# A change to a kernel

A Trainium2 kernel in raw Bass. Each change is traced through the code before it is run; then its result is given, and at the end why.

## The inputs

From the reference program:

~~~python
kernel_name = 'mk_gps_d1_gnn_r32_7a973b'
~~~

The reference program's inputs, by name, type and shape:

~~~text
x: float32 [3125, 256]
src: int32 [53125]
dst: int32 [53125]
L0_gnn_U: float32 [4, 256, 16]
L0_gnn_Dmat: float32 [256, 256]
L0_gnn_head_w: float32 [4]
L0_mix_w_qkv: float32 [256, 768]
L0_mix_b_qkv: float32 [768]
L0_mix_kln_g: float32 [32]
L0_mix_kln_b: float32 [32]
L0_mix_vln_g: float32 [32]
L0_mix_vln_b: float32 [32]
L0_mix_w1: float32 [256, 256]
L0_mix_b1: float32 [256]
L0_mix_w2: float32 [256, 256]
L0_mix_b2: float32 [256]
L0_ffn_router_w: float32 [8, 256]
L0_ffn_w1: float32 [8, 256, 256]
L0_ffn_b1: float32 [8, 256]
L0_ffn_w2: float32 [8, 256, 256]
L0_ffn_b2: float32 [8, 256]
~~~

## The kernel

This version passes the check below. Parts that the changes do not touch are left out, as marked.

~~~python
import concourse.bass as bass
from concourse import mybir
from contextlib import ExitStack
import numpy as np
F32 = mybir.dt.float32
BF16 = mybir.dt.bfloat16
I32 = mybir.dt.int32
ALU = mybir.AluOpType
ACT = mybir.ActivationFunctionType
AX = mybir.AxisListType
N, D, E = 3125, 256, 53125
P = 125
T = N // P
GT = 5
G = T // GT
EP = E // P
SIZES = (85, 85, 85, 75, 60, 35)
C = len(SIZES)
AT = [sum(SIZES[:c]) for c in range(C + 1)]
CE = max(SIZES)
# ... lines 21 to 26 left out
SW = KR + 2 * K
H, HC = 8, 32
X = 8
BIG = 1.0e38
OUT_OF_RANGE = 60000.0
LOGIT_SCALE = 1.0 / np.sqrt(np.float32(R))
# ... lines 33 to 38 stand in the diff
    def sb(name, shape, dt=F32):
        return ctx.enter_context(nc.sbuf_tensor(name, shape, dt))
    def sem(name):
        return ctx.enter_context(nc.semaphore(name))
# ... lines 43 to 48 stand in the diff
        edge_buf = sb("edge_buf", [128, 2, CE * SW])
        slot = [edge_buf[0:P, s, :].rearrange("p (j f) -> p j f", f=SW) for s in range(2)]
        small = sb("small", [128, 5 * CE * K])
        logit, dm, dl, rescale, weight = (small[0:P, n * CE * K:(n + 1) * CE * K].rearrange("p (j k) -> p j k", k=K)
                                          for n in range(5))
        xn_grad = sb("xn_grad", [128, 5 * D])
        xn = xn_grad[0:P, 0:3 * D].rearrange("p (b f) -> p b f", f=D)
        grad = xn_grad[0:P, 3 * D:5 * D].rearrange("p (b f) -> p b f", f=D)
        oh_t = [b.bitcast(BF16)[:, 0:HCE * T].rearrange("p (j a) -> p j a", a=T) for b in (xn_grad[0:P, :], small[0:P, :])]
        def small_part(at, shape):
            size = int(np.prod(shape[1:]))
            part = small[0:shape[0], at:at + size]
            if len(shape) == 3:
                part = part.rearrange("p (a b) -> p a b", b=shape[2])
            if len(shape) == 4:
                part = part.rearrange("p (a b c) -> p a b c", b=shape[2], c=shape[3])
            return part
        KA = KR + K
        cat = small_part(0, [P, 3, KA])
        car = small_part(3 * KA, [P, 2, KA])
        rows = small_part(5 * KA, [KA, 4, P + 1])
# ... lines 70 to 86 stand in the diff
        ident = sb("ident", [128, 128])
        eye2 = sb("eye2", [128, 2, D])
        tri = sb("tri", [P, P])
        iota_i = sb("iota_i", [128, 128], I32)
        iota_f = sb("iota_f", [128, 128], BF16)
        rank8_i = sb("rank8_i", [P, X], I32)
        rank8 = sb("rank8", [P, 1, X])
        ones = sb("ones", [P, 128])
# ... lines 95 to 102 left out
        wq = sb("wq", [128, 2, D])
        wkv = sb("wkv", [128, 2, 2 * D])
# ... lines 105 to 117 left out
        WqT = sb("WqT", [128, 2, D])
# ... lines 119 to 123 left out
        B_sb = sb("B_sb", [128, 2, D])
        bh_col = sb("bh_col", [128, 2])
        rw_in = sb("rw_in", [X, D])
# ... lines 127 to 134 stand in the diff
        rstd = sb("rstd", [P, T, 1])
        ss = sb("ss", [P, 3, 2 * H])
        src_i = sb("src_i", [P, EP], I32)
        dst_i = sb("dst_i", [P, EP], I32)
        dst_f = sb("dst_f", [P, EP])
        quo_i = sb("quo_i", [P, EP], I32)
        quo_f = sb("quo_f", [P, EP])
        rem_f = sb("rem_f", [P, EP])
# ... lines 143 to 145 left out
        same = sb("same", [P, EP, 1])
# ... lines 147 to 163 left out
        part_row_i = sb("part_row_i", [P, 1], I32)
        z_first = sb("z_first", [P, KR])
        z_last = sb("z_last", [P, KR])
        s_last = sb("s_last", [P, SW])
        loc = sb("loc", [P, SW])
        ew_r = sb("ew_r", [P, 4, K])
# ... lines 170 to 177 stand in the diff
        near_clear = sem("near_clear")
        u_in, gnn_in, mix_in, moe_in = sem("u_in"), sem("gnn_in"), sem("mix_in"), sem("moe_in")
        const_pool, const_ready = sem("const_pool"), sem("const_ready")
        zero_ready, zero_stored = sem("zero_ready"), sem("zero_stored")
        vch, ach, pch = sem("vector_chain"), sem("scalar_chain"), sem("pool_chain")
        stat_ready, root_ready = sem("stat_ready"), sem("root_ready")
        rstd_ready = sem("rstd_ready")
        xn_ready, xn_turned, xT_ready = sem("xn_ready"), sem("xn_turned"), sem("xT_ready")
# ... lines 186 to 189 left out
        zd_in = [sem(f"zd_in{c}") for c in range(C)]
        zd_free = sem("zd_free")
        zs_in = [sem(f"zs_in{c}") for c in range(C)]
# ... lines 193 to 195 left out
        state_stored = [sem(f"state_stored{c}") for c in range(C)]
# ... lines 197 to 201 left out
        base_ready = sem("base_ready")
        up_done, h_ready, down_done, y_used = sem("up_done"), sem("h_ready"), sem("down_done"), sem("y_used")
# ... lines 204 to 207 left out
        loc_ready = sem("loc_ready")
        agg_in = [sem(f"agg_in{g}") for g in range(G)]
        agg_ready, agg_turned, aggT_ready = sem("agg_ready"), sem("agg_turned"), sem("aggT_ready")
# ... lines 211 to 220 stand in the diff
            count_ = [0]
            def link(ins, wait=True):
                count_[0] += 1
                ins.then_inc(s, 1)
# ... lines 225 to 232 stand in the diff
        dst_v = dst.rearrange("(p j) -> p j", j=EP)
        def two(w):
            return w.rearrange("(c p) f -> p c f", p=128)
        @block.sync
        def _(sp):
            for g in range(G):
                sp.dma_start(acc[:, g * GT:(g + 1) * GT, :], x_v[:, g * GT:(g + 1) * GT, :]).then_inc(x_in[g], 16)
# ... lines 240 to 242 left out
            sp.dma_start(dst_i[:], dst_v).then_inc(dst_in, 16)
            sp.dma_start(src_i[:], src.rearrange("(p j) -> p j", j=EP)).then_inc(src_in, 16)
            sp.wait_ge(near_clear, 2)
            sp.dma_start(prev_last[1:P, :], dst_v[0:P - 1, EP - 1:EP], allow_slow_non_contiguous=True).then_inc(near_in, 16)
            sp.dma_start(next_first[0:P - 1, :], dst_v[1:P, 0:1], allow_slow_non_contiguous=True).then_inc(near_in, 16)
            sp.wait_ge(zero_ready, 1)
            for c in range(EP // CE):
                sp.dma_start(zd_v[:, c * CE * KR:(c + 1) * CE * KR], zd_buf[0:P, :]).then_inc(zero_stored, 16)
            for g in range(G):
                sp.wait_ge(zu_ready, (g + 1) * GT)
                sp.dma_start(zu_v[:, g * GT:(g + 1) * GT, :], zu_sb[:, g * GT:(g + 1) * GT, :]).then_inc(zu_stored, 16)
            sp.wait_ge(zd_scattered, 16 * T)
            def store_states(c):
                sp.wait_ge(state_ready, c + 1)
                sp.dma_start(st_v[:, AT[c] * SW:AT[c + 1] * SW], edge_buf[0:P, c % 2, 0:SIZES[c] * SW]).then_inc(state_stored[c], 16)
            for c in range(C):
                if c:
                    sp.wait_ge(zd_free, c)
                sp.dma_start(zd_buf[0:P, 0:SIZES[c] * KR], zd_v[:, AT[c] * KR:AT[c + 1] * KR]).then_inc(zd_in[c], 16)
# ... lines 262 to 279 stand in the diff
        def _(pool):
            link = chain(pool, pch)
            gp = nc.gpsimd
            gp.memset(prev_last[:], -1).then_inc(near_clear, 1)
            gp.memset(next_first[:], -1).then_inc(near_clear, 1)
            link(gp.memset(ident[:], 0.0), False)
            link(gp.memset(tri[:], 1.0))
            gp.affine_select(out=ident[:], in_=ident[:], compare_op=ALU.not_equal, fill=1.0, base=0,
                             pattern=[[-1, 128]], channel_multiplier=1).then_inc(const_pool, 1)
            gp.affine_select(out=tri[:], in_=tri[:], compare_op=ALU.is_gt, fill=0.0, base=0,
# ... lines 290 to 295 stand in the diff
                for j in range(SIZES[c]):
                    gp.indirect_dma_start(
                        out=slot[c % 2][:, j, 0:KR], out_offset=None, in_=zu_dram,
                        in_offset=bass.IndirectOffsetOnAxis(ap=src_i[:, AT[c] + j:AT[c] + j + 1], axis=0)
# ... lines 300 to 302 left out
            pool.wait_ge(zu_stored, 16 * G)
            gp.indirect_dma_start(out=z_first[:], out_offset=None, in_=zu_dram,
                                  in_offset=bass.IndirectOffsetOnAxis(ap=dst_i[:, 0:1], axis=0)).then_inc(zfirst_in, 16)
# ... lines 306 to 308 left out
            for t in range(T):
                gp.indirect_dma_start(
                    out=zd_dram, out_offset=bass.IndirectOffsetOnAxis(ap=start_row[:, t:t + 1], axis=0),
                    in_=zu_sb[:, t, :], in_offset=None, bounds_check=E - 1, oob_is_err=False).then_inc(zd_scattered, 16)
            pool.wait_ge(hot_used, HCH)
            gather(1)
            for c in range(2, C):
                pool.wait_ge(state_stored[c - 2], 16)
                gather(c)
            for c in range(C):
                pool.wait_ge(state_stored[c], 16)
            pool.wait_ge(fix_rows, 1)
            pool.wait_ge(loc_ready, 1)
            gp.indirect_dma_start(out=s_last[:], out_offset=None, in_=st_dram,
                                  in_offset=bass.IndirectOffsetOnAxis(ap=fix_row_i[:, 0:1], axis=0)).then_inc(fix_in, 16)
            pool.wait_ge(fix_rows, 2)
            gp.indirect_dma_start(
                out=st_dram, out_offset=bass.IndirectOffsetOnAxis(ap=fix_row_i[:, 1:2], axis=0),
                in_=s_last[:], in_offset=None, bounds_check=E - 1, oob_is_err=False).then_inc(fix_out, 16)
            pool.wait_ge(fix_out, 16)
            pool.wait_ge(zd_scattered, 16 * T)
# ... lines 330 to 335 stand in the diff
            def layernorm_roots(n):
                act.wait_ge(stat_ready, n + 1)
                sc.activation(sd[:, (n % G) * GT:(n % G + 1) * GT, :], mv[:, (n % G) * GT:(n % G + 1) * GT, 1:2], ACT.Sqrt).then_inc(root_ready, 1)
            def evict_zu(t):
                act.wait_ge(zu_done, t + 1)
                sc.activation(zu_sb[:, t, :], bank[2 + t % 2][0:P, 0:KR], ACT.Copy).then_inc(zu_ready, 1)
            layernorm_roots(0)
            for t in range(T):
                if t % GT == 0 and t // GT + 1 < G:
                    layernorm_roots(t // GT + 1)
                act.wait_ge(xn_turned, t + 1)
                sc.activation(xT[:, :, t * P:(t + 1) * P],
                              bank[t % 2][:, 0:2 * P].rearrange("p (c n) -> p c n", c=2), ACT.Copy).then_inc(xT_ready, 1)
# ... lines 349 to 351 left out
            for h in range(K):
                act.dma_start(hw_own[h * R:(h + 1) * R, :], head_w[h:h + 1].rearrange("(a b) -> a b", a=1).to_broadcast([R, 1])).then_inc(gnn_in, 16)
            act.dma_start(hw_all[:], head_w.rearrange("(a k) -> a k", a=1).to_broadcast([KR, K])).then_inc(gnn_in, 16)
            act.dma_start(D_sb[:], two(Dmat)).then_inc(gnn_in, 16)
            act.dma_start(wqkv[:], two(w_qkv)).then_inc(mix_in, 16)
# ... lines 357 to 360 left out
            for row, v in ((gk_row, kln_g), (bk_row, kln_b)):
                act.dma_start(row[:, 0, :], v.rearrange("(a f) -> a f", a=1).to_broadcast([128, HC])).then_inc(mix_in, 16)
# ... lines 363 to 365 left out
            act.dma_start(w1_sb[:], two(w1)).then_inc(mix_in, 16)
            act.dma_start(w2_sb[:], two(w2)).then_inc(mix_in, 16)
            act.dma_start(b2_row[:], b2.rearrange("(a f) -> a f", a=1)).then_inc(mix_in, 16)
            for m in range(2):
# ... lines 370 to 376 stand in the diff
            def edge_exps(c):
                act.wait_ge(exp_in, 2 * c + 1)
                sc.activation(weight[:, 0:SIZES[c], :], dl[:, 0:SIZES[c], :], ACT.Exp, scale=LOGIT_SCALE).then_inc(exp_done, 1)
                act.wait_ge(exp_in, 2 * c + 2)
                sc.activation(rescale[:, 0:SIZES[c], :], dm[:, 0:SIZES[c], :], ACT.Exp, scale=LOGIT_SCALE).then_inc(exp_done, 1)
            def kv_root(t):
                act.wait_ge(var_ready, t + 1)
                sc.activation(ss[:, t % 3, :], ss[:, t % 3, :], ACT.Sqrt).then_inc(std_ready, 1)
            for t in range(T):
# ... lines 386 to 390 left out
                sc.activation(sq[:, t % 2, :], bank[t % 3][0:P, :], ACT.Square).then_inc(sq_ready, 1)
# ... lines 392 to 394 left out
            for g in range(G):
                if g >= 2:
                    edge_exps(g + 1)
                for q in range(4):
# ... lines 399 to 401 left out
                    sc.activation(hT[:, g % 2, m, o:o + w], bank[q][:, 0:w], ACT.Gelu, bias=bh_col[:, m:m + 1]).then_inc(h_ready, 1)
            for n in range(4):
# ... lines 404 to 408 left out
                sc.activation(buf, buf, ACT.Exp, scale=LOGIT_SCALE).then_inc(cexp_done, 1)
            for t in range(T):
# ... lines 411 to 413 left out
                sc.activation(aggT[:, t % 2, :], bank[t % 2][0:KR, 0:P], ACT.Copy).then_inc(aggT_ready, 1)
            for g in range(G):
                layernorm_roots(G + g)
            for t in range(T):
                act.wait_ge(xn2_turned, t + 1)
                sc.activation(xT[:, :, t * P:(t + 1) * P],
# ... lines 420 to 440 stand in the diff
            tr = nc.tensor.transpose
            pe.wait_ge(const_pool, 2)
            pe.wait_ge(u_in, 32)
# ... lines 444 to 450 left out
            for t in range(T):
# ... lines 452 to 456 left out
                last.then_inc(xn_turned, 1)
# ... lines 458 to 471 left out
            mm(bank[4][0:P, 0:T], zero_b[:, :], zero_b[:, 0:T], start=False, stop=True).then_inc(hot_used, 1)
            pe.wait_ge(tot_ready, 1)
            mm(bank[4][0:P, T:T + 1], tri[:, :], incl[:, T - 1:T], start=True, stop=True).then_inc(base_done, 1)
# ... lines 475 to 486 left out
            for c in range(2):
                last = mm(bank[5][0:KR, 0:D], U_sb[:, c, :], M_sb[:, c, :], start=c == 0, stop=c == 1)
            last.then_inc(prep_pe, 1)
            pe.wait_ge(prep_dve, 4)
            for g in range(2):
# ... lines 492 to 498 stand in the diff
            pe.wait_ge(prep_dve, 6)
            def kvt(t):
# ... lines 501 to 507 left out
                mm(bank[6][:, 0:D], ones[:, :], khv[:, t % 2, 0:D], start=t == 0, stop=t == T - 1).then_inc(kvt_step, 1)
            for t in range(T):
# ... lines 510 to 513 left out
                mm(bank[t % 3][0:P, :], ones[0:1, 0:P], bkv_row[:, :], start=False, stop=True).then_inc(kv_done, 1)
# ... lines 515 to 540 left out
            def mix_down(g):
                pe.wait_ge(h_ready, (g + 1) * 4)
                for u in range(GT):
# ... lines 544 to 548 left out
                    mm(bank[4 + y % 4][0:P, 0:D], ones[0:1, 0:P], b2_row[:, :], start=False, stop=True).then_inc(down_done, 1)
# ... lines 550 to 568 left out
            def grad_agg(t):
                pe.wait_ge(aggT_ready, t + 1)
                mm(bank[4 + t % 4][0:P, 0:D], aggT[:, t % 2, :], UM_sb[:, :], start=False, stop=True).then_inc(ssa_done, 1)
# ... lines 572 to 574 left out
            for t in range(T):
                pe.wait_ge(agg_ready, t // GT + 1)
                if t >= 2:
                    pe.wait_ge(aggT_ready, t - 1)
                tr(bank[t % 2][0:KR, 0:P], agg[:, t, 0:KR], ident[0:P, 0:P]).then_inc(agg_turned, 1)
# ... lines 580 to 584 left out
            def route(t):
                pe.wait_ge(xT2_ready, t + 1)
                for c in range(2):
                    last = mm(bank[6][0:P, t * X:(t + 1) * X], xT[:, c, t * P:(t + 1) * P], rwT[:, c, :], start=c == 0, stop=c == 1)
                last.then_inc(logit_done, 1)
            pe.wait_ge(grad_ready, T)
            for t in range(T):
                pe.wait_ge(xn2_ready, t + 1)
# ... lines 593 to 646 stand in the diff
            link = chain(dve, vch)
            def layernorm_stats(g, n):
                for u in range(GT):
                    link(v.bn_stats(stats[:, g * GT + u, :], acc[:, g * GT + u, :]), u == GT - 1)
                for u in range(GT):
                    link(v.bn_aggr(mv[:, g * GT + u, :], stats[:, g * GT + u, :]), u == GT - 1)
                part = mv[:, g * GT:(g + 1) * GT, 1:2]
# ... lines 654 to 657 left out
            def normalise(t, ready, turned):
                if t >= 3:
                    dve.wait_ge(turned, t - 2)
                v.tensor_scalar(xn[:, t % 3, :], acc[:, t, :], mv[:, t, 0:1], rstd[:, t, :], ALU.subtract, ALU.mult).then_inc(ready, 1)
            dve.wait_ge(x_in[0], 16)
            layernorm_stats(0, 0)
            for g in range(G):
# ... lines 665 to 668 left out
                for u in range(GT):
                    t = g * GT + u
                    normalise(t, xn_ready, xn_turned)
            def add_normalised(ready, n, normalised):
                dve.wait_ge(normalised, T)
                link(v.tensor_tensor(mv[:, :, 0:1], mv[:, :, 0:1], rstd[:], ALU.mult))
                link(v.tensor_scalar(rstd[:], rstd[:], 1.0, None, ALU.add))
# ... lines 676 to 687 stand in the diff
            v.memset(KVT[:], 0.0).then_inc(const_ready, 1)
            dve.wait_ge(dst_in, 16)
            dve.wait_ge(near_in, 32)
            link(v.tensor_copy(dst_f[:], dst_i[:]))
            link(v.tensor_scalar(quo_i[:], dst_f[:], 1.0 / T, -(T - 1) / 2.0 / T, ALU.mult, ALU.add))
            link(v.tensor_copy(quo_f[:], quo_i[:]))
            for lim, op, sign in ((-0.5, ALU.is_lt, -1.0), (T - 0.5, ALU.is_gt, 1.0)):
# ... lines 695 to 700 left out
            dve.wait_ge(xn_turned, T)
            for c in range(HCH):
# ... lines 703 to 708 left out
                v.tensor_tensor(oh_t[c % 2], rem_b[:, c * HCE:(c + 1) * HCE, :].to_broadcast([P, HCE, T]),
                                iota_f[0:P, 0:T].rearrange("p (a b) -> p a b", a=1).to_broadcast([P, HCE, T]), ALU.is_equal).then_inc(hot_ready, 1)
# ... lines 711 to 783 left out
            v.tensor_copy(rwT[:], bank[7][:, 0:2 * X].rearrange("p (c f) -> p c f", c=2)).then_inc(prep_dve, 1)
            v.tensor_copy(eb1_col[:], bank[7][:, 32:32 + 2 * X]).then_inc(prep_dve, 1)
# ... lines 786 to 880 left out
            v.tensor_scalar(B_sb[:], bank[7][:, :].rearrange("p (c f) -> p c f", c=2), 1.0 / N, None, ALU.mult).then_inc(prep_dve, 1)
# ... lines 882 to 885 left out
            for c in range(3, C):
                fill_rows(c)
                edge_chunk(c)
                for t in range(MIX_AT[c - 3], MIX_AT[c - 2]):
                    dve.wait_ge(down_done, t + 1)
                    v.tensor_tensor(acc[:, t, :], acc[:, t, :], bank[4 + t % 4][0:P, 0:D], ALU.add).then_inc(y_used, 1)
# ... lines 892 to 906 left out
            v.tensor_tensor(rows[:, 0, 0:P], rows[:, 0, 0:P], mx[:, 1:P + 1], ALU.subtract).then_inc(cexp_in, 2)
# ... lines 908 to 923 left out
            v.tensor_tensor(lm, lm, nm, ALU.subtract).then_inc(cexp_in, 2)
# ... lines 925 to 930 left out
            def normalise_sums(g):
                dve.wait_ge(agg_in[g], 16 * GT)
# ... lines 933 to 937 left out
                v.tensor_tensor(a4, a4, rden[:, ts].rearrange("p t (k a) -> p t k a", a=1).to_broadcast([P, GT, K, R]), ALU.mult).then_inc(agg_ready, 1)
            normalise_sums(0)
            for t in range(T):
# ... lines 941 to 945 left out
                link(v.tensor_tensor(acc[:, t, :], grad[:, t % 2, :], acc[:, t, :], ALU.add), t % GT == GT - 1)
                if t % GT == GT - 1:
                    layernorm_stats(t // GT, 0)
            for g in range(G):
# ... lines 950 to 962 stand in the diff
            dve.wait_ge(pexp_done, 1)
            link(v.tensor_reduce(den[:, :, 0], pr[:], AX.X, ALU.add))
# ... lines 965 to 996 stand in the diff
def kernel(**inputs):
    import concourse.bacc as bacc
    from concourse.bass_utils import run_bass_kernel_spmd
# ... lines 1000 to 1009 left out
~~~

## The check

Each version is built for the chip and then run in the instruction-level simulator with its race detector on. The run must end, and the outputs must be finite and agree with the reference within bounds. A version can fail by a data race, a semaphore race, a deadlock, NaN or inf, wrong values, a read of memory that it has not written, or a refusal by the build. The simulator fills memory that was never written with NaN and refuses most reads of bytes that still belong to an earlier tile. The race detector takes semaphore waits and drains, with what follows from them, as order. Queue order serves between TensorE's matmuls and transposes, except in the row-tile case below; on another engine it does not order a compute instruction's write after an earlier compute instruction's read, whatever the distance. It also counts as data races, when nothing orders them, two engines on one PSUM bank and 32-partition quadrant, reads included; two matmuls from different row tiles of one tiling mode into one bank and quadrant; and two Pool instructions in which different Q7 cores both read or both write the same 16 partitions, the cores being counted from each operand's start partition. A wait on an engine's compute instruction covers its earlier compute instructions. Most reads of SBUF or PSUM bytes last written under another tensor's name are refused, padding included.

## Change 1, to the kernel above

~~~diff
--- before.py
+++ after.py
@@ -33,6 +33,11 @@
 EPS = 1e-5
 COLS = GT * P
 HALF = ((0, 313), (313, 312))
+TOP = 2
+M = TOP * T
+ST = (TOP * N + X * 127) // 128
+PIECE = 10
+RING = 4
 def build(nc, x, src, dst, U, Dmat, head_w, w_qkv, b_qkv, kln_g, kln_b, vln_g, vln_b,
           w1, b1, w2, b2, router_w, ew1, eb1, ew2, eb2, out):
     ctx = ExitStack()
@@ -43,6 +48,8 @@
     with ctx:
         zu_dram = nc.dram_tensor("zu_table", (N, KR), F32).ap()
         zd_dram = nc.dram_tensor("zd_rows", (E, KR), F32).ap()
+        xn2_dram = nc.dram_tensor("xn2_table", (N, D), F32).ap()
+        y_dram = nc.dram_tensor("expert_rows", (TOP * N, D), F32).ap()
         st_dram = nc.dram_tensor("edge_states", (E, SW), F32).ap()
         acc = sb("acc", [P, T, D])
         xT = sb("xT", [128, 2, N])
@@ -70,17 +77,29 @@
         moe_at = 5 * KA + 4 * (P + 1)
         lg = small_part(moe_at, [P, T, X])
         pr = small_part(moe_at + T * X, [P, T, X])
-        oh = small_part(moe_at + 2 * T * X, [P, 2, T, X])
+        oh = small_part(moe_at + 2 * T * X, [P, X, M])
         zd_buf = sb("zd_buf", [128, CE * KR])
         oh_i = [b.bitcast(BF16)[:, 0:HCE * P].rearrange("p (j a) -> p j a", a=P)
                 for b in (edge_buf[0:P, 1, :], zd_buf[0:P, :])]
         zd = zd_buf[0:P, :].rearrange("p (j f) -> p j f", f=KR)
-        ew = zd_buf[:, 0:2 * 4 * D].rearrange("p (s w c f) -> p s w c f", s=2, w=2, c=2)
+        edge_flat = edge_buf[:, :, :].rearrange("p s f -> p (s f)")
+        xn2 = edge_flat[0:P, 0:T * D].rearrange("p (t f) -> p t f", f=D)
+        ew1_sb = edge_flat[:, T * D:T * D + X * 2 * D].rearrange("p (e c f) -> p e c f", c=2, f=D)
+        ew2_sb = zd_buf[:, 0:X * 2 * D].rearrange("p (e c f) -> p e c f", c=2, f=D)
+        y_ring = zd_buf[:, X * 2 * D:X * 2 * D + RING * D].rearrange("p (s f) -> p s f", f=D)
+        xT_flat = xT[:, :, :].rearrange("p c n -> p (c n)")
+        back = [b.rearrange("p (k t f) -> p k t f", k=TOP, f=D)
+                for b in [edge_flat[0:P, g * TOP * GT * D:(g + 1) * TOP * GT * D] for g in range(G - 1)]
+                + [xT_flat[0:P, 0:TOP * GT * D]]]
+        hot_lane = [xT_flat[0:P, n * PIECE * 128:(n + 1) * PIECE * 128].rearrange("p (m b) -> p m b", b=128) for n in range(2)]
+        hot_tile = xT_flat[0:P, 2 * PIECE * 128:2 * PIECE * 128 + M * ST].rearrange("p (m a) -> p m a", a=ST)
+        x_ring = xn_grad[:, 0:RING * D].rearrange("p (s f) -> p s f", f=D)
         hbuf = sb("hbuf", [128, 2 * 2 * COLS])
         hT = hbuf[:, :].rearrange("p (b m n) -> p b m n", b=2, m=2)
         khv = hbuf[0:P, 0:1024].rearrange("p (b f) -> p b f", b=2)
         wqkv = hbuf[:, 0:6 * D].rearrange("p (c f) -> p c f", c=2)
         Q_sb = hbuf[:, 6 * D:8 * D].rearrange("p (c f) -> p c f", c=2)
+        eb2_all = hbuf[:, 0:X * D].rearrange("p (e f) -> p e f", f=D)
         sq = hbuf[0:P, 1024:2048].rearrange("p (b f) -> p b f", b=2)
         agg = sb("agg", [P, T, SW])
         zu_sb = agg[:, :, 0:KR]
@@ -127,8 +146,28 @@
         rwT = sb("rwT", [128, 2, X])
         eb1_in = sb("eb1_in", [2 * X, 128])
         eb1_col = sb("eb1_col", [128, 2 * X])
-        eb_pair = sb("eb_pair", [128, 4])
-        eb2_sb = sb("eb2_sb", [X, D])
+        w1_tile = wkv[:, :, :].rearrange("p b (c f) -> p b c f", c=2)
+        xg_T = wq[:, :, :].rearrange("p b (c n) -> p b c n", c=2)
+        eh_T = WqT[:, :, :].rearrange("p b (m n) -> p b m n", m=2)
+        b1_tile = sb("b1_tile", [128, 2, 2])
+        tile_i = sb("tile_i", [128, ST], I32)
+        tile_start = sb("tile_start", [128, 1, ST])
+        val_i = sb("val_i", [P, M], I32)
+        val = sb("val", [P, M, 1])
+        cnt = sb("cnt", [P, X])
+        ntile = sb("ntile", [P, X])
+        tile_end = sb("tile_end", [P, X])
+        off = sb("off", [P, X, 1])
+        pos_m = sb("pos_m", [P, M, 1])
+        lane = sb("lane", [P, M, 1])
+        lane_i = sb("lane_i", [P, M], I32)
+        fixl = sb("fixl", [P, M, 1])
+        expert_i = sb("expert_i", [P, ST], I32)
+        expert_f = sb("expert_f", [P, ST])
+        slot_v = sb("slot_v", [128, ST])
+        slot_w = sb("slot_w", [128, ST])
+        in_row = sb("in_row", [128, ST], I32)
+        out_row = sb("out_row", [128, ST], I32)
         stats = sb("stats", [P, T, 6])
         mv = sb("mv", [P, T, 2])
         sd = sb("sd", [P, T, 1])
@@ -170,8 +209,6 @@
         rden = sb("rden", [P, T, K])
         aggT = sb("aggT", [KR, 2, P])
         tp = sb("tp", [P, 6, T, 1])
-        comb = sb("comb", [P, T, X])
-        combT = sb("combT", [X, 2, P])
         bank = [ctx.enter_context(nc.psum_tensor(f"bank{i}", [128, 512], F32)) for i in range(8)]
         x_in = [sem(f"x_in{g}") for g in range(G)]
         dst_in, src_in, near_in = sem("dst_in"), sem("src_in"), sem("near_in")
@@ -211,10 +248,15 @@
         ssa_done = sem("ssa_done")
         xn2_ready, xn2_turned, xT2_ready = sem("xn2_ready"), sem("xn2_turned"), sem("xT2_ready")
         logit_done, pexp_in, pexp_done = sem("logit_done"), sem("pexp_in"), sem("pexp_done")
-        comb_ready, comb_turned, combT_ready, bias_done = sem("comb_ready"), sem("comb_turned"), sem("combT_ready"), sem("bias_done")
-        ew_in = [sem(f"ew_in{s}") for s in range(2)]
-        eup_done, eh_ready, edown_done, acc_step = sem("eup_done"), sem("eh_ready"), sem("edown_done"), sem("acc_step")
-        eb_ready = sem("eb_ready")
+        xn2_stored, ew_in = sem("xn2_stored"), sem("ew_in")
+        cnt_ready, cnt_summed = sem("cnt_ready"), sem("cnt_summed")
+        map_hot, map_used, map_done, slots_ready = sem("map_hot"), sem("map_used"), sem("map_done"), sem("slots_ready")
+        xg_in = [sem(f"xg_in{s}") for s in range(RING)]
+        xg_turned, xgT_ready, w1_ready = sem("xg_turned"), sem("xgT_ready"), sem("w1_ready")
+        eup_done, eh_ready, edown_done, y_ready = sem("eup_done"), sem("eh_ready"), sem("edown_done"), sem("y_ready")
+        y_out = [sem(f"y_out{s}") for s in range(RING)]
+        back_in = [sem(f"back_in{g}") for g in range(G)]
+        acc_step = sem("acc_step")
         out_stored = sem("out_stored")
         block = ctx.enter_context(nc.Block())
         def chain(eng, s):
@@ -225,8 +267,21 @@
                 if wait:
                     eng.wait_ge(s, count_[0])
             return link
+        def tile_steps(eng, step):
+            for n in range(RING):
+                step(0, n)
+            with eng.Fori(0, ST // RING - 2) as i:
+                for n in range(RING, 2 * RING):
+                    step(i, n)
+            for n in range(ST - RING, ST):
+                step(0, n)
+        def expert_of(eng, i, n):
+            return eng.value_load(expert_i[0:1, bass.ds(i * RING + n, 1)] if not isinstance(i, int) else expert_i[0:1, n:n + 1],
+                                  min_val=0, max_val=X - 1)
         x_v = x.rearrange("(i t) f -> i t f", t=T)
         out_v = out.rearrange("(i t) f -> i t f", t=T)
+        xn2_v = xn2_dram.rearrange("(i t) f -> i t f", t=T)
+        y_v = y_dram.rearrange("(k i t) f -> i k t f", k=TOP, t=T)
         zu_v = zu_dram.rearrange("(i t) f -> i t f", t=T)
         zd_v = zd_dram.rearrange("(p j) f -> p (j f)", p=P)
         st_v = st_dram.rearrange("(p j) f -> p (j f)", p=P)
@@ -262,18 +317,22 @@
                 if c >= 1:
                     store_states(c - 1)
             sp.wait_ge(zd_free, C)
-            for e in range(2):
-                for w, wd in enumerate((ew1, ew2)):
-                    sp.dma_start(ew[:, e, w, :, :], two(wd[e])).then_inc(ew_in[e], 16)
+            sp.dma_start(ew2_sb[:], ew2.rearrange("e (c p) f -> p e c f", p=128)).then_inc(ew_in, 16)
             store_states(C - 1)
-            with sp.Fori(0, X // 2 - 1) as ep:
-                for s in range(2):
-                    sp.wait_ge(edown_done, ep * (2 * T) + (s + 1) * T)
-                    for w, wd in enumerate((ew1, ew2)):
-                        sp.dma_start(ew[:, s, w, :, :],
-                                     wd[bass.ds(ep * 2 + (s + 2), 1)].rearrange("e (c p) f -> p (e c) f", p=128)).then_inc(ew_in[s], 16)
+            for c in range(C):
+                sp.wait_ge(state_stored[c], 16)
+            sp.dma_start(ew1_sb[:], ew1.rearrange("e (c p) f -> p e c f", p=128)).then_inc(ew_in, 16)
+            sp.wait_ge(down_done, T)
+            sp.dma_start(eb2_all[:], eb2.rearrange("(a e) f -> a e f", a=1).to_broadcast([128, X, D])).then_inc(ew_in, 16)
             for g in range(G):
-                sp.wait_ge(acc_step, X * T + (g + 1) * GT)
+                sp.wait_ge(xn2_ready, (g + 1) * GT)
+                sp.dma_start(xn2_v[:, g * GT:(g + 1) * GT, :], xn2[:, g * GT:(g + 1) * GT, :]).then_inc(xn2_stored, 16)
+            for s in range(RING):
+                sp.wait_ge(y_out[s], 16 * (ST // RING))
+            for g in range(G):
+                sp.dma_start(back[g][:], y_v[:, :, g * GT:(g + 1) * GT, :]).then_inc(back_in[g], 16)
+            for g in range(G):
+                sp.wait_ge(acc_step, T + (g + 1) * GT * TOP)
                 sp.dma_start(out_v[:, g * GT:(g + 1) * GT, :], acc[:, g * GT:(g + 1) * GT, :]).then_inc(out_stored, 16)
             sp.wait_ge(out_stored, 16 * G)
         @block.gpsimd
@@ -290,6 +349,8 @@
                              pattern=[[1, P]], channel_multiplier=-1).then_inc(const_pool, 1)
             gp.iota(iota_i[:], pattern=[[1, 128]], base=0, channel_multiplier=0).then_inc(const_pool, 1)
             gp.iota(rank8_i[:], pattern=[[-1, X]], base=X, channel_multiplier=0).then_inc(const_pool, 1)
+            gp.iota(tile_i[:], pattern=[[128, ST]], base=0, channel_multiplier=0).then_inc(const_pool, 1)
+            gp.iota(val_i[:], pattern=[[N, TOP], [1, T]], base=1, channel_multiplier=T).then_inc(const_pool, 1)
             gp.iota(part_row_i[:], pattern=[[0, 1]], base=0, channel_multiplier=EP).then_inc(const_pool, 1)
             gp.memset(zd_buf[0:P, :], 0.0).then_inc(zero_ready, 1)
             def gather(c):
@@ -330,6 +391,23 @@
             for t in range(T):
                 gp.indirect_dma_start(out=agg[:, t, :], out_offset=None, in_=st_dram,
                                       in_offset=bass.IndirectOffsetOnAxis(ap=end_row[:, t:t + 1], axis=0)).then_inc(agg_in[t // GT], 16)
+            def gather_tokens(u):
+                if u >= RING:
+                    pool.wait_ge(xg_turned, u - RING + 1)
+                gp.indirect_dma_start(out=x_ring[:, u % RING, :], out_offset=None, in_=xn2_dram,
+                                      in_offset=bass.IndirectOffsetOnAxis(ap=in_row[:, u:u + 1], axis=0)).then_inc(xg_in[u % RING], 16)
+            LEAD = 5
+            pool.wait_ge(xn2_stored, 16 * G)
+            pool.wait_ge(slots_ready, 1)
+            for u in range(ST + LEAD):
+                if u < ST:
+                    gather_tokens(u)
+                if u >= LEAD:
+                    o = u - LEAD
+                    pool.wait_ge(y_ready, o + 1)
+                    gp.indirect_dma_start(
+                        out=y_dram, out_offset=bass.IndirectOffsetOnAxis(ap=out_row[:, o:o + 1], axis=0),
+                        in_=y_ring[:, o % RING, :], in_offset=None, bounds_check=TOP * N - 1, oob_is_err=False).then_inc(y_out[o % RING], 16)
         @block.scalar
         def _(act):
             sc = nc.scalar
@@ -370,7 +448,6 @@
                 act.dma_start(b1_col[:, m:m + 1], b1[m * 128:(m + 1) * 128].rearrange("(a b) -> a b", b=1)).then_inc(mix_in, 16)
             act.dma_start(rw_in[:], router_w).then_inc(moe_in, 16)
             act.dma_start(eb1_in[:], eb1.rearrange("e (m p) -> (e m) p", p=128)).then_inc(moe_in, 16)
-            act.dma_start(eb2_sb[:], eb2).then_inc(moe_in, 16)
             act.wait_ge(hw_exp_in, 1)
             sc.activation(hw_all[:], hw_all[:], ACT.Exp, bias=hw_m[:, 1:2]).then_inc(hw_exp, 1)
             sc.activation(hw_own[:], hw_own[:], ACT.Exp, bias=hw_m[:, 1:2]).then_inc(hw_exp, 1)
@@ -420,21 +497,27 @@
                               bank[4 + t % 2][:, 0:2 * P].rearrange("p (c n) -> p c n", c=2), ACT.Copy).then_inc(xT2_ready, 1)
             act.wait_ge(pexp_in, 1)
             sc.activation(pr[:], lg[:], ACT.Exp).then_inc(pexp_done, 1)
-            for t in range(T):
-                act.wait_ge(comb_turned, t + 1)
-                if t >= 2:
-                    act.wait_ge(bias_done, t - 1)
-                sc.activation(combT[:, t % 2, :], bank[t % 2][0:X, 0:P], ACT.Copy).then_inc(combT_ready, 1)
-            NU = 2 * G * 4
-            with act.Fori(0, X // 2) as ep:
-                act.wait_ge(eb_ready, ep + 1)
-                for n in range(2 * G):
-                    s, g = n // G, n % G
-                    for q in range(4):
-                        m, (o, w) = q // 2, HALF[q % 2]
-                        act.wait_ge(eup_done, ep * NU + (n * 4 + q + 1))
-                        sc.activation(hT[:, n % 2, m, o:o + w], bank[q][:, 0:w], ACT.Gelu,
-                                      bias=eb_pair[:, s * 2 + m:s * 2 + m + 1]).then_inc(eh_ready, 1)
+            def evict_tokens(i, n):
+                act.wait_ge(xg_turned, i * RING + (n + 1))
+                if n >= 2:
+                    act.wait_ge(eup_done, i * RING + (n - 1))
+                sc.activation(xg_T[:, n % 2], bank[n % 2][:, 0:2 * 128].rearrange("p (c n) -> p c n", c=2), ACT.Copy).then_inc(xgT_ready, 1)
+            def gelu_tile(i, n):
+                act.wait_ge(eup_done, i * RING + (n + 1))
+                if n >= 2:
+                    act.wait_ge(edown_done, i * RING + (n - 1))
+                for m in range(2):
+                    sc.activation(eh_T[:, n % 2, m, :], bank[2 + n % 2][:, m * 128:(m + 1) * 128], ACT.Gelu,
+                                  bias=b1_tile[:, n % 2, m:m + 1]).then_inc(eh_ready, 1)
+            evict_tokens(0, 0)
+            evict_tokens(0, 1)
+            gelu_tile(0, 0)
+            def act_step(i, n):
+                if n + 2 < ST:
+                    evict_tokens(i, n + 2)
+                if n + 1 < ST:
+                    gelu_tile(i, n + 1)
+            tile_steps(act, act_step)
         @block.tensor
         def _(pe):
             mm = nc.tensor.matmul
@@ -492,7 +575,7 @@
                 for c in range(2):
                     last = tr(bank[6][:, g * D + c * 128:g * D + (c + 1) * 128], wq[:, c, g * 128:(g + 1) * 128], ident[:, :])
             last.then_inc(prep_pe, 1)
-            pe.wait_ge(moe_in, 48)
+            pe.wait_ge(moe_in, 32)
             for c in range(2):
                 tr(bank[7][:, c * X:(c + 1) * X], rw_in[:, c * 128:(c + 1) * 128], ident[0:X, 0:X])
             tr(bank[7][:, 32:32 + 2 * X], eb1_in[:, :], ident[0:2 * X, 0:2 * X]).then_inc(prep_pe, 1)
@@ -593,54 +676,58 @@
                 if t >= 2:
                     pe.wait_ge(xT2_ready, t - 1)
                 for c in range(2):
-                    last = tr(bank[4 + t % 2][:, c * P:(c + 1) * P], xn[:, t % 3, c * 128:(c + 1) * 128], ident[0:P, 0:P])
+                    last = tr(bank[4 + t % 2][:, c * P:(c + 1) * P], xn2[:, t, c * 128:(c + 1) * 128], ident[0:P, 0:P])
                 last.then_inc(xn2_turned, 1)
                 if t >= 1:
                     route(t - 1)
             route(T - 1)
-            pe.wait_ge(comb_ready, 1)
-            def moe_bias(t):
-                pe.wait_ge(combT_ready, t + 1)
-                if t >= 2:
-                    pe.wait_ge(acc_step, t - 1)
-                mm(bank[2 + t % 2][0:P, 0:D], combT[:, t % 2, :], eb2_sb[:, :], start=True, stop=True).then_inc(bias_done, 1)
-            for t in range(T):
-                if t >= 2:
-                    pe.wait_ge(combT_ready, t - 1)
-                tr(bank[t % 2][0:X, 0:P], comb[:, t, :], ident[0:P, 0:P]).then_inc(comb_turned, 1)
-                if t >= 1:
-                    moe_bias(t - 1)
-            moe_bias(T - 1)
-            pe.wait_ge(acc_step, T)
-            NU = 2 * G * 4
-            with pe.Fori(0, X // 2) as ep:
-                def up(n):
-                    s, g = n // G, n % G
-                    if g == 0:
-                        pe.wait_ge(ew_in[s], (ep + 1) * 32)
-                    for q in range(4):
-                        m, (o, w) = q // 2, HALF[q % 2]
-                        if n:
-                            pe.wait_ge(eh_ready, ep * NU + ((n - 1) * 4 + q + 1))
-                        for c in range(2):
-                            last = mm(bank[q][:, 0:w], ew[:, s, 0, c, m * 128:(m + 1) * 128],
-                                      xT[:, c, g * COLS + o:g * COLS + o + w], start=c == 0, stop=c == 1)
-                        last.then_inc(eup_done, 1)
-                def down(n):
-                    s, g = n // G, n % G
-                    pe.wait_ge(eh_ready, ep * NU + (n + 1) * 4)
-                    for u in range(GT):
-                        y = n * GT + u
-                        pe.wait_ge(acc_step, ep * (2 * T) + (T + y - 3))
-                        for m in range(2):
-                            last = mm(bank[4 + y % 4][0:P, 0:D], hT[:, n % 2, m, u * P:(u + 1) * P], ew[:, s, 1, m, :],
-                                      start=m == 0, stop=m == 1)
-                        last.then_inc(edown_done, 1)
-                up(0)
-                for n in range(2 * G):
-                    if n + 1 < 2 * G:
-                        up(n + 1)
-                    down(n)
+            pe.wait_ge(cnt_ready, 1)
+            mm(bank[7][0:P, 0:X], tri[:, :], cnt[:, :], start=True, stop=True)
+            mm(bank[7][0:P, X:2 * X], ones[:, 0:P], cnt[:, :], start=True, stop=True).then_inc(cnt_summed, 1)
+            for m in range(M):
+                if m % PIECE == 0:
+                    pe.wait_ge(map_hot, m // PIECE + 1)
+                last = mm(bank[0][:, 0:ST], hot_lane[m // PIECE % 2][:, m % PIECE, :], hot_tile[:, m, :], start=m == 0, stop=m == M - 1)
+                if m % PIECE == PIECE - 1:
+                    last.then_inc(map_used, 1)
+            pe.wait_ge(slots_ready, 1)
+            pe.wait_ge(ew_in, 48)
+            def turn_tokens(i, n):
+                pe.wait_ge(xg_in[n % RING], i * 16 + 16 * (n // RING + 1))
+                if n >= 2:
+                    pe.wait_ge(xgT_ready, i * RING + (n - 1))
+                for c in range(2):
+                    last = tr(bank[n % 2][:, c * 128:(c + 1) * 128], x_ring[:, n % RING, c * 128:(c + 1) * 128], ident[:, :])
+                last.then_inc(xg_turned, 1)
+            def up_tile(i, n):
+                pe.wait_ge(xgT_ready, i * RING + (n + 1))
+                pe.wait_ge(w1_ready, i * RING + (n + 1))
+                if n >= 2:
+                    pe.wait_ge(eh_ready, i * (2 * RING) + 2 * (n - 1))
+                for m in range(2):
+                    for c in range(2):
+                        last = mm(bank[2 + n % 2][:, m * 128:(m + 1) * 128], w1_tile[:, n % 2, c, m * 128:(m + 1) * 128],
+                                  xg_T[:, n % 2, c, :], start=c == 0, stop=c == 1)
+                last.then_inc(eup_done, 1)
+            def down_tile(i, n):
+                e = expert_of(pe, i, n)
+                pe.wait_ge(eh_ready, i * (2 * RING) + 2 * (n + 1))
+                if n >= 2:
+                    pe.wait_ge(y_ready, i * RING + (n - 1))
+                for m in range(2):
+                    last = mm(bank[4 + n % 2][:, 0:D], eh_T[:, n % 2, m, :],
+                              ew2_sb[:, bass.ds(e, 1), m, :].rearrange("p e f -> p (e f)"), start=m == 0, stop=m == 1)
+                last.then_inc(edown_done, 1)
+            turn_tokens(0, 0)
+            turn_tokens(0, 1)
+            up_tile(0, 0)
+            def pe_step(i, n):
+                if n + 2 < ST:
+                    turn_tokens(i, n + 2)
+                if n + 1 < ST:
+                    up_tile(i, n + 1)
+                down_tile(i, n)
+            tile_steps(pe, pe_step)
         @block.vector
         def _(dve):
             v = nc.vector
@@ -676,12 +763,14 @@
                 for t in range(T):
                     v.tensor_scalar(acc[:, t, :], acc[:, t, :], rstd[:, t, :], mv[:, t, 0:1], ALU.mult, ALU.subtract).then_inc(ready, 1)
                 dve.wait_ge(ready, n)
-            dve.wait_ge(const_pool, 5)
+            dve.wait_ge(const_pool, 7)
             link(v.memset(ones[:], 1.0), False)
             link(v.memset(zero_b[:], 0.0), False)
             link(v.tensor_copy(iota_f[:], iota_i[:]), False)
             link(v.tensor_copy(rank8[:, 0, :], rank8_i[:]), False)
             link(v.tensor_copy(part_row[:], part_row_i[:]), False)
+            link(v.tensor_copy(tile_start[:, 0, :], tile_i[:]), False)
+            link(v.tensor_copy(val[:, :, 0], val_i[:]), False)
             link(v.memset(eye2[:], 0.0))
             for c in range(2):
                 link(v.tensor_copy(eye2[:, c, c * 128:(c + 1) * 128], ident[:, :]), c == 1)
@@ -950,13 +1039,12 @@
                 reciprocal_roots(g, G + g)
                 for u in range(GT):
                     t = g * GT + u
-                    if t < 3:
-                        dve.wait_ge(xn_turned, T)
-                    normalise(t, xn2_ready, xn2_turned)
-            add_normalised(base_ready, 2 * T, xn2_ready)
+                    v.tensor_scalar(xn2[:, t, :], acc[:, t, :], mv[:, t, 0:1], rstd[:, t, :], ALU.subtract, ALU.mult).then_inc(xn2_ready, 1)
+            one_m = same[:, 0:M * X, 0]
+            link(v.memset(one_m, 1.0))
             dve.wait_ge(logit_done, T)
             link(v.tensor_copy(lg[:], bank[6][0:P, 0:T * X].rearrange("p (t e) -> p t e", e=X)))
-            mxl, den, p1, p2, pick, nrm = (tp[:, n, :, :] for n in range(6))
+            mxl, den, c1, c2, pick, nrm = (tp[:, n, :, :] for n in range(6))
             wide = [P, T, X]
             link(v.tensor_reduce(mxl[:, :, 0], lg[:], AX.X, ALU.max))
             v.tensor_tensor(lg[:], lg[:], mxl.to_broadcast(wide), ALU.subtract).then_inc(pexp_in, 1)
@@ -965,32 +1053,102 @@
             link(v.reciprocal(den, den))
             link(v.tensor_tensor(pr[:], pr[:], den.to_broadcast(wide), ALU.mult))
             r8 = rank8[:, :, :].to_broadcast(wide)
-            for n, top in enumerate((p1, p2)):
+            for n, top in enumerate((c1, c2)):
+                hot = oh[:, :, n * T:(n + 1) * T].rearrange("p e t -> p t e")
                 link(v.tensor_reduce(top[:, :, 0], pr[:], AX.X, ALU.max))
-                link(v.tensor_tensor(oh[:, n], pr[:], top.to_broadcast(wide), ALU.is_equal))
-                link(v.tensor_tensor(oh[:, n], oh[:, n], r8, ALU.mult))
-                link(v.tensor_reduce(pick[:, :, 0], oh[:, n], AX.X, ALU.max))
-                link(v.tensor_tensor(oh[:, n], pick.to_broadcast(wide), r8, ALU.is_equal))
+                link(v.tensor_tensor(hot, pr[:], top.to_broadcast(wide), ALU.is_equal))
+                link(v.tensor_tensor(hot, hot, r8, ALU.mult))
+                link(v.tensor_reduce(pick[:, :, 0], hot, AX.X, ALU.max))
+                link(v.tensor_tensor(hot, pick.to_broadcast(wide), r8, ALU.is_equal))
                 if n == 0:
-                    link(v.scalar_tensor_tensor(pr[:], oh[:, 0], -2.0, pr[:], ALU.mult, ALU.add))
-            link(v.tensor_tensor(nrm, p1, p2, ALU.add))
+                    link(v.scalar_tensor_tensor(pr[:], hot, -2.0, pr[:], ALU.mult, ALU.add))
+            scan = rem_f[:, 0:X * M].rearrange("p (e m) -> p e m", m=M)
+            posx = quo_f[:, 0:X * M].rearrange("p (e m) -> p e m", m=M)
+            over = dst_f[:, 0:X * T].rearrange("p (e a) -> p e a", a=T)
+            link(v.tensor_tensor_scan(rem_f[:, 0:X * M], one_m, oh[:, :, :].rearrange("p e m -> p (e m)"), 0.0, ALU.mult, ALU.add))
+            last_of = scan[:, :, M - 1:M].rearrange("p e a -> p (e a)")
+            link(v.tensor_copy(cnt[:, 0:1], last_of[:, 0:1]), False)
+            v.tensor_tensor(cnt[:, 1:X], last_of[:, 1:X], last_of[:, 0:X - 1], ALU.subtract).then_inc(cnt_ready, 1)
+            dve.wait_ge(cnt_ready, 1)
+            link(v.tensor_tensor(off[:, :, 0], cnt[:], last_of, ALU.subtract))
+            dve.wait_ge(cnt_summed, 1)
+            link(v.tensor_tensor(over, bank[7][0:P, X:2 * X].rearrange("p (e a) -> p e a", a=1).to_broadcast([P, X, T]),
+                                 tile_start[0:P, :, 0:T].to_broadcast([P, X, T]), ALU.is_gt))
+            link(v.tensor_reduce(ntile[:], over, AX.X, ALU.add), False)
+            link(v.tensor_tensor(off[:, :, 0], bank[7][0:P, 0:X], off[:, :, 0], ALU.add))
+            link(v.tensor_tensor_scan(tile_end[:], one_m[:, 0:X], ntile[:], 0.0, ALU.mult, ALU.add))
+            link(v.tensor_tensor(ntile[:], tile_end[:], ntile[:], ALU.subtract))
+            link(v.tensor_scalar(ntile[:], ntile[:], 128.0, -1.0, ALU.mult, ALU.add))
+            link(v.tensor_tensor(off[:, :, 0], off[:, :, 0], ntile[:], ALU.add))
+            link(v.tensor_tensor(posx, scan, off[:, :, :].to_broadcast([P, X, M]), ALU.add))
+            link(v.tensor_tensor(posx, posx, oh[:], ALU.mult))
+            link(v.tensor_reduce(pos_m[:, :, 0], posx.rearrange("p e m -> p m e"), AX.X, ALU.add))
+            link(v.tensor_scalar(lane_i[:], pos_m[:, :, 0], -63.5, 1.0 / 128, ALU.add, ALU.mult))
+            link(v.tensor_copy(lane[:, :, 0], lane_i[:]))
+            link(v.scalar_tensor_tensor(lane[:], lane[:], -128.0, pos_m[:], ALU.mult, ALU.add))
+            link(v.tensor_scalar(fixl[:], lane[:], 127.5, -128.0, ALU.is_gt, ALU.mult))
+            link(v.tensor_tensor(lane[:], lane[:], fixl[:], ALU.add))
+            link(v.tensor_tensor(pos_m[:], pos_m[:], lane[:], ALU.subtract))
+            dve.wait_ge(logit_done, T)
+            for n in range(M // PIECE):
+                ms = slice(n * PIECE, (n + 1) * PIECE)
+                if n >= 2:
+                    dve.wait_ge(map_used, n - 1)
+                link(v.tensor_tensor(hot_lane[n % 2], lane[:, ms].to_broadcast([P, PIECE, 128]),
+                                     iota_f[0:P, :].rearrange("p (a b) -> p a b", a=1).to_broadcast([P, PIECE, 128]), ALU.is_equal), False)
+                link(v.tensor_tensor(hot_tile[:, ms], pos_m[:, ms].to_broadcast([P, PIECE, ST]),
+                                     tile_start[0:P].to_broadcast([P, PIECE, ST]), ALU.is_equal))
+                v.tensor_tensor(hot_tile[:, ms], hot_tile[:, ms], val[:, ms].to_broadcast([P, PIECE, ST]), ALU.mult).then_inc(map_hot, 1)
+            owner = rem_f[:, 0:0 + X * 50].rearrange("p (a e) -> p a e", e=X)
+            for o, w in ((0, 50), (50, ST - 50)):
+                link(v.tensor_scalar(tile_end[:], tile_end[:], 128.0, None, ALU.mult)) if o == 0 else None
+                link(v.tensor_tensor(owner[:, 0:w], tile_end[:].rearrange("p (a e) -> p a e", a=1).to_broadcast([P, w, X]),
+                                     tile_start[0:P, 0, o:o + w].rearrange("p (a b) -> p a b", b=1).to_broadcast([P, w, X]), ALU.is_le))
+                link(v.tensor_reduce(expert_f[:, o:o + w], owner[:, 0:w], AX.X, ALU.add))
+            link(v.tensor_scalar(expert_f[:], expert_f[:], float(X - 1), None, ALU.min))
+            link(v.tensor_copy(expert_i[:], expert_f[:]))
+            dve.wait_ge(map_used, M // PIECE)
+            link(v.tensor_scalar(slot_v[:], bank[0][:, 0:ST], -1.0, None, ALU.add))
+            link(v.tensor_scalar(slot_w[:], slot_v[:], N - 0.5, -float(N), ALU.is_gt, ALU.mult))
+            link(v.tensor_tensor(slot_w[:], slot_w[:], slot_v[:], ALU.add))
+            link(v.tensor_scalar(in_row[:], slot_w[:], 0.0, None, ALU.max))
+            link(v.tensor_scalar(slot_w[:], slot_v[:], 0.0, OUT_OF_RANGE, ALU.is_lt, ALU.mult))
+            v.tensor_tensor(out_row[:], slot_w[:], slot_v[:], ALU.add).then_inc(slots_ready, 1)
+            def fetch_w1(i, n):
+                e = expert_of(dve, i, n)
+                if n >= 2:
+                    dve.wait_ge(eh_ready, i * (2 * RING) + 2 * (n - 1))
+                link(v.tensor_scalar(b1_tile[:, n % 2, :], eb1_col[:, bass.ds(e * 2, 2)], 1.0, None, ALU.mult), False)
+                v.tensor_scalar(w1_tile[:, n % 2], ew1_sb[:, bass.ds(e, 1)].rearrange("p e c f -> p (e c) f"), 1.0, None, ALU.mult).then_inc(w1_ready, 1)
+            def add_b2(i, n):
+                e = expert_of(dve, i, n)
+                dve.wait_ge(edown_done, i * RING + (n + 1))
+                if n >= RING:
+                    dve.wait_ge(y_out[n % RING], i * 16 + 16 * (n // RING))
+                v.tensor_tensor(y_ring[:, n % RING, :], bank[4 + n % 2][:, 0:D],
+                                eb2_all[:, bass.ds(e, 1), :].rearrange("p e f -> p (e f)"), ALU.add).then_inc(y_ready, 1)
+            dve.wait_ge(ew_in, 48)
+            fetch_w1(0, 0)
+            fetch_w1(0, 1)
+            for t in range(T):
+                v.tensor_tensor(acc[:, t, :], acc[:, t, :], xn2[:, t, :], ALU.add).then_inc(acc_step, 1)
+            link(v.tensor_tensor(nrm, c1, c2, ALU.add))
             link(v.tensor_scalar(nrm, nrm, 1e-12, None, ALU.max))
             link(v.reciprocal(nrm, nrm))
-            for n, top in enumerate((p1, p2)):
+            for top in (c1, c2):
                 link(v.tensor_tensor(top, top, nrm, ALU.mult))
-                link(v.tensor_tensor(oh[:, n], oh[:, n], top.to_broadcast(wide), ALU.mult))
-            v.tensor_tensor(comb[:], oh[:, 0], oh[:, 1], ALU.add).then_inc(comb_ready, 1)
-            for t in range(T):
-                dve.wait_ge(bias_done, t + 1)
-                v.tensor_tensor(acc[:, t, :], acc[:, t, :], bank[2 + t % 2][0:P, 0:D], ALU.add).then_inc(acc_step, 1)
-            with dve.Fori(0, X // 2) as ep:
-                v.tensor_copy(eb_pair[:], eb1_col[:, bass.ds(ep * 4, 4)]).then_inc(eb_ready, 1)
-                for y in range(2 * T):
-                    s, t = y // T, y % T
-                    dve.wait_ge(edown_done, ep * (2 * T) + (y + 1))
-                    dve.wait_ge(acc_step, ep * (2 * T) + (y + 1))
-                    v.scalar_tensor_tensor(acc[:, t, :], bank[4 + y % 4][0:P, 0:D],
-                                           comb[:, t, bass.ds(ep * 2 + s, 1)], acc[:, t, :], ALU.mult, ALU.add).then_inc(acc_step, 1)
+            def dve_step(i, n):
+                if n + 2 < ST:
+                    fetch_w1(i, n + 2)
+                add_b2(i, n)
+            tile_steps(dve, dve_step)
+            for g in range(G):
+                dve.wait_ge(back_in[g], 16)
+                for k, top in enumerate((c1, c2)):
+                    dve.wait_ge(acc_step, T + (g * TOP + k) * GT)
+                    for u in range(GT):
+                        t = g * GT + u
+                        v.scalar_tensor_tensor(acc[:, t, :], back[g][:, k, u, :], top[:, t, :], acc[:, t, :], ALU.mult, ALU.add).then_inc(acc_step, 1)
 _INS = ["x", "src", "dst", "L0_gnn_U", "L0_gnn_Dmat", "L0_gnn_head_w", "L0_mix_w_qkv", "L0_mix_b_qkv",
         "L0_mix_kln_g", "L0_mix_kln_b", "L0_mix_vln_g", "L0_mix_vln_b", "L0_mix_w1", "L0_mix_b1",
         "L0_mix_w2", "L0_mix_b2", "L0_ffn_router_w", "L0_ffn_w1", "L0_ffn_b1", "L0_ffn_w2", "L0_ffn_b2"]
~~~

### Trace

1. The diff, hunk by hunk.
 - Constants: TOP=2, M=50, ST=(6250+1016)//128=56, PIECE=10, RING=4.
 - DRAM: `xn2_dram` and `y_dram` are new.
 - Views: `oh` becomes [P,X,M]. `xn2`, `ew1_sb`, `back` lie on `edge_buf`; `ew2_sb`, `y_ring` on `zd_buf`; `hot_lane`, `hot_tile`, `back[4]` on `xT`; `x_ring` on `xn_grad`; `eb2_all` on `hbuf`.
 - SBUF: small routing tensors come in; `eb2_sb`, `comb`, `combT`, `eb_pair` go. `wkv`, `wq`, `WqT` get second uses.
 - Semaphores are replaced; helpers `tile_steps` and `expert_of` appear.
 - SP: weight loads, xn2 store, read-back, output waits. Pool: two iotas, token gathers, row scatters. ACT: evict and Gelu per tile.
 - PE: xn2 transposes, count sums, slot map (bank 0), three-stage tile pipeline (banks 0-5); `moe_in` 48 to 32.
 - DVE: `const_pool` 7, routing arithmetic, weight copies, bias add, final combine.

2. Sizes. `xT` holds 2·3125=6250 words; 2560+50·56=5360 fit, and `back[4]` takes 2560. `x_ring` takes 1024 of 1280 and `eb2_all` 2048 of 2500. `zd_buf` needs 4096+1024=5120 of 85·KR, so KR must be at least 61; `edge_buf` needs 10496 of 170·SW. KR's definition is left out. New tensors take about 3.3 KiB per partition and removed ones about 2.8, so growth is small.

3. Does the loop cover 56 tiles? `Fori(0, X // 2)` served four expert pairs, so the end is exclusive. `step(0,n)` does 0-3, `Fori(0,12)` with n=4..7 does 4-51, the tail does 52-55. The parity n%2 survives because RING is even.

4. Is the routing right? `tri` keeps 1 where column exceeds partition, so `tri.T@cnt` is an exclusive prefix. The flat scan gives inclusive ranks; `cnt - last_of` subtracts earlier experts' counts; the tile base times 128 minus 1 makes positions zero-based. One expert gets at most 3125 tokens, 25 tiles, and T=25 comparisons count them. Total tiles reach at most 56. The lane: at pos 127, (127-63.5)/128=0.496 gives 0; at 128, 0.504 gives 1 with rounding, or 0 with truncation, where lane 128 is corrected by `fixl`. Either conversion works.

5. Slot map. `val` = 1+k·3125+25p+t matches `y_v` and `xn2_v`. Empty slots sum to 0, so slot_v=-1, in_row=0, out_row=59999, beyond `bounds_check=TOP * N - 1`. The 50 matmuls open bank 0 once and nothing else uses it until `slots_ready`. The Trainium skill's PSUM page says VectorE takes at most one PSUM tensor input; each new operation has one or none.

6. May `hot_lane` overwrite `xT`? `dve.wait_ge(logit_done, T)` covers PE's last reads. Piece 2 waits `map_used` 1, which frees buffer 0; piece 4 waits 3. `slot_v` waits 5, the total. Closed.

7. `xn2` on `edge_buf`: DVE gets there after `agg_in`, and Pool issues those gathers after every `state_stored`. Stores from the buffer have landed. `ew1_sb` is loaded after all six `state_stored` waits. Could DVE still read the last slot in the left-out lines 892-906? Those lines are not printed, so the point is not settled; the printed lines contain no such read.

8. `eb2_all` waits `down_done` T, when PE has finished `hT`. `ew2_sb` waits `zd_free` C. `ew_in` reaches 48 only with all three loads, and both consumers wait 48.

9. Token ring. Gather 4 waits `xg_turned` 1, tile 0 turned. PE tile 4i+n waits `xg_in` 16·(i+n//4+1): tile 4 needs 32 on slot 0, tile 55 needs 224. Can gather u+4 help meet u's wait on the same semaphore? It is issued after tile u was turned, which follows that wait, so no. `x_ring` rows are all 128 written.

10. PE/ACT/DVE buffers.
 - Turning n waits `xgT_ready` n-1: tile n-2 left the bank.
 - Evicting n waits `eup_done` n-1: tile n-2's `xg_T` was consumed.
 - Up n waits `eh_ready` 2(n-1): tile n-2's Gelus read bank 2+n%2.
 - Gelu n waits `edown_done` n-1 before writing `eh_T`.
 - Down n waits `y_ready` n-1 before writing bank 4+n%2.
 - `fetch_w1` n waits `eh_ready` 2(n-1), which covers both `w1_tile` readers and the bias readers.
 In the loop, tile 30 (i=6, n=6) gives 6·8+10=58=2·29. Each bank has one party at a time.

11. Deadlock? PE step n turns n+2, ups n+1, downs n. Up n+1 needs `fetch_w1(n+1)`, made in DVE step n-1, which needs Gelu n-1 from ACT step n-2. Gather n+2 follows scatter n-4 on Pool, needing y of tile n-4. `add_b2` n needs scatter n-4, issued at Pool trip n+1, before which gather n+1 needs only tile n-3 turned. Every chain runs to older tiles.

12. `link` inside a hardware loop: Python counts it once, the chip 48 times, so `vector_chain` runs ahead. Would a later wait pass early? The nrm links stand before `tile_steps(dve, dve_step)`, loop links use `False`, and the final combine uses `acc_step`. No later wait exists.

13. Read-back. SP waits all four `y_out` at 224, i.e. 56 scatters; this follows every read of `xn2`, `ew1_sb` and the map. Each of the 6250 rows was scattered once. The combine waits `acc_step` 25+(2g+k)·5: k=1 of g=0 waits 30, after five first-choice adds. SP waits 35 for group 0, both choices. `acc + xn2` equals the old `add_normalised`.

14. Scatters in flight write distinct rows, and each ring slot is protected by `y_out` before reuse: `add_b2` 4 waits 16. `const_pool` 7 counts ident, tri, four tables and `part_row_i`. `moe_in` 32 matches its two remaining loads.

15. Legality: `value_load` with a register column and the register-indexed matmul operand depend on the builder; old code already used `bass.ds` in operands and DMA sources. Register demand of the unrolled loads (about 24 on DVE) cannot be decided here.

16. Forecast: the counts, banks and rings close. The riskiest new access is the `ew1_sb` load over `edge_buf`, covered on the printed lines by the six `sp.wait_ge(state_stored[c], 16)`; left-out reads of the last chunk are the chief residual risk, and a build refusal the next. A pass is expected.

Verdict before the run: it passes the check (chance of passing: 72 in 100).

### Result

The version passed the check.

## Why change 1 passed

A near version failed with a data race:

~~~text
RaceCondition: Single-core race (core 0)
WRITE(slot_w) without proper synchronization with prior op READ(slot_w) which is DVE instruction #1480, but this WRITE is only synchronized with DVE instructions through #1479.
Prior Instruction I-7747 : DVE TensorScalarPtr wait:S[vector_chain]>=434 out=[dt.int32@in_row_set:[[56, 128], [1, 56]]] in=[dt.float32@slot_w_set:[[56, 128], [1, 56]], 0] op0=AluOpType.max reverse0=False op1=AluOpType.bypass reverse1=False apply_transpose=False is_tensor_scalar_addr=False is_scalar_tensor_tensor=False is_tensor_tensor_scan=False negate_second_output=False  update:S[vector_chain]++1
[cut]
~~~

From that version to this one:

~~~diff
--- before.py
+++ after.py
@@ -1112,5 +1112,5 @@
             link(v.tensor_scalar(slot_w[:], slot_v[:], N - 0.5, -float(N), ALU.is_gt, ALU.mult))
             link(v.tensor_tensor(slot_w[:], slot_w[:], slot_v[:], ALU.add))
-            link(v.tensor_scalar(in_row[:], slot_w[:], 0.0, None, ALU.max), False)
+            link(v.tensor_scalar(in_row[:], slot_w[:], 0.0, None, ALU.max))
             link(v.tensor_scalar(slot_w[:], slot_v[:], 0.0, OUT_OF_RANGE, ALU.is_lt, ALU.mult))
             v.tensor_tensor(out_row[:], slot_w[:], slot_v[:], ALU.add).then_inc(slots_ready, 1)
~~~

The tightest place on the printed lines is `slot_w`, which is used twice. `link(v.tensor_scalar(in_row[:], slot_w[:], 0.0, None, ALU.max))` reads it, and the next line, `link(v.tensor_scalar(slot_w[:], slot_v[:], 0.0, OUT_OF_RANGE, ALU.is_lt, ALU.mult))`, overwrites it, both on VectorE.

The rule comes from the check: queue order outside TensorE does not order a compute instruction's write after an earlier compute instruction's read. `link` with its default `wait` adds `eng.wait_ge(s, count_[0])` after the read, so the overwrite starts after the read has completed.

The near version passed `False` on the read. The read still incremented `vector_chain`, but nothing waited for it before the overwrite. Its message names the read, #1480 with `out=` `in_row` and `in=` `slot_w`, and says the write was synchronised only through #1479. The message is cut before the writer's instruction; likely it is the `OUT_OF_RANGE` line, the next write to `slot_w`.

Two other values left unwaited with `False` are covered by the wait of the next `link` before anything overwrites them: after `hot_lane` it is the one that writes `hot_tile`, and after the `ntile` reduction the one that writes `off`. The vector engine page measures stale same-engine reads after writes; it does not state this write-after-read case, so its effect on a chip is not run.

The trace in hindsight. No step examined the pair that broke the near version: step 5 checked the values of `slot_v`, `in_row` and `out_row`, not the wait between the read of `slot_w` and its overwrite. Steps 6 and 9 to 14 close the other main risks.

Step 2, "New tensors take about 3.3 KiB": the declarations sum to 3136 bytes, about 3.1 KiB. Step 12, "Python counts it once, the chip 48 times": the loop body holds four such links, counted four times, each run 12 times, 48 in all; its conclusion stands.

Step 2 on KR and step 7 on the last chunk rested on left-out lines; step 15 was undecided on registers and operand legality. The pass settles these for the build and simulator.

To carry over. When a change reuses a small VectorE scratch tensor, check that each read of it is covered before the next write to it, by a wait on that read or on a later VectorE compute instruction, or by an explicit drain, since the checker does not take VectorE queue order as ordering a write after a read.
